# A change to a kernel

A Trainium2 kernel in raw Bass. Each change is traced through the code before it is run; then its result is given, and at the end why.

## The inputs

From the reference program:

~~~python
kernel_name = 'mk_cond_resid_d2_seqx_r4_b7c9f4'
_drawn_inputs = setup_inputs
def setup_inputs(seed: int=0):
    np.random.seed(seed)
    _w = jnp.asarray
    def _rec_inputs():
        import jax
        import jax.numpy as jnp
        _rk = jax.random.key(seed)
        x = -0.000125 + 0.9999 * jax.random.normal(jax.random.fold_in(_rk, 1), (32, 256, 256), jnp.float32)
        _lenS = 256 - jax.random.randint(jax.random.fold_in(_rk, 7), (32,), 0, max(1, 256 // 4) + 1, jnp.int32)
        _lenS2 = 256 - jax.random.randint(jax.random.fold_in(_rk, 8), (32,), 0, max(1, 256 // 4) + 1, jnp.int32)
        cond_1024 = 0.00782532 + 1.00527 * jax.random.normal(jax.random.fold_in(_rk, 11), (32, 256), jnp.float32)
        return (x, cond_1024)
    x, cond_1024 = _rec_inputs()
    def _L0_cond_setup():
        import jax, jax.numpy as jnp
        import numpy as np
        INV_SQRT2 = 0.7071067811865476
        key = jax.random.key(seed)
        k1, k2, k3, k4 = jax.random.split(key, 4)
        B, N, d = (8, 1024, 256)
        scale = 1.0 / np.sqrt(d)
        return {'v': jax.random.normal(k1, (B, N, d), dtype=jnp.float32), 'q_pool': jax.random.normal(k2, (B, d), dtype=jnp.float32), 'W1': jax.random.normal(k3, (d, d), dtype=jnp.float32) * scale, 'b1': jnp.zeros((d,), dtype=jnp.float32), 'W2': jax.random.normal(k4, (d, d), dtype=jnp.float32) * scale, 'b2': jnp.zeros((d,), dtype=jnp.float32)}
    _L0_cond_all = _L0_cond_setup()
    _L0_cond_in = {k: v for k, v in _L0_cond_all.items() if k in ('W1', 'b1', 'W2', 'b2')}
    del _L0_cond_all
    def _L1_cond_setup():
        import jax, jax.numpy as jnp
        import numpy as np
        N, T, D, H = (64, 128, 256, 256)
        key = jax.random.key(seed)
        k1, k2, k3, k4 = jax.random.split(key, 4)
        x = jax.random.normal(k1, (N, T, D), dtype=jnp.float32)
        h0 = jax.random.normal(k2, (N, H), dtype=jnp.float32)
        Wx = jax.random.normal(k3, (D, H), dtype=jnp.float32) / np.sqrt(D)
        Wh = jax.random.normal(k4, (H, H), dtype=jnp.float32) / np.sqrt(H)
        b = jnp.zeros((H,), dtype=jnp.float32)
        return {'x': x, 'h0': h0, 'Wx': Wx, 'Wh': Wh, 'b': b}
    _L1_cond_all = _L1_cond_setup()
    _L1_cond_in = {k: v for k, v in _L1_cond_all.items() if k in ('Wx', 'Wh', 'b')}
    del _L1_cond_all
    return {'x': x, 'cond_1024': cond_1024, 'L0_cond_W1': _L0_cond_in['W1'], 'L0_cond_b1': _L0_cond_in['b1'], 'L0_cond_W2': _L0_cond_in['W2'], 'L0_cond_b2': _L0_cond_in['b2'], 'L1_cond_Wx': _L1_cond_in['Wx'], 'L1_cond_Wh': _L1_cond_in['Wh'], 'L1_cond_b': _L1_cond_in['b']}
def setup_inputs(seed=0):
    import zlib
    import numpy as np
    out = dict(_drawn_inputs(seed))
    spreads = {'L0_cond_b1': (0.0, 0.8), 'L0_cond_b2': (0.0, 0.8), 'L1_cond_b': (0.0, 0.475)}
    factors = {}
    for name, (base, spread) in spreads.items():
        noise = np.random.default_rng([zlib.crc32(name.encode()), seed]).standard_normal(out[name].shape)
        drawn = base * np.exp(spread * noise) if base else spread * noise
        out[name] = jnp.asarray(drawn.astype(out[name].dtype))
    for name, factor in factors.items():
        out[name] = (out[name] * factor).astype(out[name].dtype)
    return out
~~~

## The kernel

This version passes the check below.

~~~python
from contextlib import ExitStack
import concourse.bass as bass
from concourse import mybir
F32 = mybir.dt.float32
BF16 = mybir.dt.bfloat16
F16 = mybir.dt.float16
ALU = mybir.AluOpType
ACT = mybir.ActivationFunctionType
AX = mybir.AxisListType.X
P = 128
DMA = 16
I32 = mybir.dt.int32
EXPONENT = 0x7F000000
def build(nc, x, w1_cond, w2, wx, wh, b_rows, out):
    CHUNKS, HALVES, N = x.shape[1:]
    D = HALVES * P
    B = w1_cond.shape[2] - D - 2
    CS = N // B
    T = CHUNKS * CS
    assert (B, D, T, CS) == (32, 256, 256, 16)
    BLOCKS = [(0, 0), (0, 1), (1, 1), (1, 0)]
    SPLIT = 3 * P
    with ExitStack() as ctx:
        def sb(name, shape, dt=F32):
            return ctx.enter_context(nc.sbuf_tensor(name, shape, dt))
        def sem(name):
            return ctx.enter_context(nc.semaphore(name))
        w1_t = sb("w1_t", [P, HALVES, D + B + 2])
        w2_t = sb("w2_t", [P, HALVES, D])
        wx_sb = sb("wx_sb", [P, HALVES, D])
        wh_floor = sb("wh_floor", [P, 1 + HALVES * D])
        wh_sb = wh_floor[:, 1:]
        half_b = sb("half_b", [P, HALVES, 2])
        ones = sb("ones", [P, P], BF16)
        small = sb("small", [P, P], BF16)
        largest = sb("largest", [P, 1])
        scale_t = sb("scale_t", [P, 1])
        unscale = sb("unscale", [P, 1])
        wh_a = sb("wh_a", [P, SPLIT], F16)
        wh_b = sb("wh_b", [P, SPLIT], F16)
        wh_last = sb("wh_last", [P, P])
        h0 = sb("h0", [P, HALVES, B])
        scales = sb("scales", [P, 256], BF16)
        gate_consts = sb("gate_consts", [P, 2])
        gate_terms = sb("gate_terms", [P, 2])
        b_parts = sb("b_parts", [P, D])
        z = sb("z", [P, HALVES, B])
        tanh_z = sb("tanh_z", [P, HALVES, B])
        silu2 = sb("silu2", [P, HALVES, B])
        g_t = sb("g_t", [P, HALVES, B])
        x1 = sb("x1", [P, CHUNKS, HALVES, N])
        h_t = sb("h_t", [P, CHUNKS, HALVES, N])
        h1 = sb("h1", [P, 2, HALVES, B], F16)
        h2 = sb("h2", [P, 2, HALVES, B], F16)
        banks = [[ctx.enter_context(nc.psum_tensor(f"banks_{s}{e}", [P, HALVES, 512], F32)) for e in range(2)]
                 for s in range(2)]
        bank = [[[b[:, m, :] for m in range(HALVES)] for b in slot] for slot in banks]
        pre = [[[b[:, 0:N // 2].rearrange("p (s b) -> p s b", b=B) for b in parity] for parity in slot]
               for slot in bank]
        scale_ps = bank[1][1][1][:, 256:257]
        COPIES = 4
        z_ps = [[bank[1][0][m][:, 256 + layer * P:256 + (layer + 1) * P].rearrange("p (n b) -> p n b", b=B)
                 for m in range(HALVES)] for layer in range(2)]
        b_loaded = sem("b_loaded")
        w1_loaded = [sem(f"w1_loaded_{k}") for k in range(HALVES)]
        w2_loaded = sem("w2_loaded")
        wx_loaded = sem("wx_loaded")
        wh_loaded = sem("wh_loaded")
        x_first_loaded = sem("x_first_loaded")
        x_loaded = [sem(f"x_loaded_{c}") for c in range(CHUNKS)]
        ones_ready = sem("ones_ready")
        half_b_ready = sem("half_b_ready")
        b_cleared = sem("b_cleared")
        b_ready = sem("b_ready")
        floor_ready = sem("floor_ready")
        small_ready = sem("small_ready")
        consts_ready = sem("consts_ready")
        largest_ready = sem("largest_ready")
        scale_product = sem("scale_product")
        unscale_ready = sem("unscale_ready")
        scale_ready = sem("scale_ready")
        h0_ready = sem("h0_ready")
        scales_ready = sem("scales_ready")
        terms_ready = sem("terms_ready")
        wh_a_ready = sem("wh_a_ready")
        wh_b_ready = sem("wh_b_ready")
        wh_last_ready = sem("wh_last_ready")
        z1_product = sem("z1_product")
        z2_product = sem("z2_product")
        z_ready = sem("z_ready")
        tanh_z1_ready = sem("tanh_z1_ready")
        tanh_z2_ready = sem("tanh_z2_ready")
        silu_ready = sem("silu_ready")
        g_ready = sem("g_ready")
        x1_ready = sem("x1_ready")
        pre_ready = [sem(f"pre_ready_{m}") for m in range(HALVES)]
        h1_ready = [sem(f"h1_ready_{m}") for m in range(HALVES)]
        h_ready = sem("h_ready")
        h2_ready = [sem(f"h2_ready_{m}") for m in range(HALVES)]
        out_ready = sem("out_ready")
        out_stored = sem("out_stored")
        STORES = [(c, 0, CS, (c + 1) * CS // 2) for c in range(CHUNKS - 1)]
        STORES += [(CHUNKS - 1, 0, 8, T // 2 - 4), (CHUNKS - 1, 8, 4, T // 2 - 2), (CHUNKS - 1, 12, 2, T // 2 - 1),
                   (CHUNKS - 1, 14, 2, T // 2)]
        FIRST = N // 2
        BIAS_AT = {7: (0, 0), 8: (0, 1), 11: (1, 0), 12: (1, 1)}
        def high_half(tile):
            return tile.bitcast(BF16).rearrange("p (n two) -> p n two", two=2)[:, :, 1]
        block = ctx.enter_context(nc.Block())
        @block.sync
        def _(sp):
            sp.dma_start(w1_t[:, 0, :], w1_cond[:, 0, :]).then_inc(w1_loaded[0], DMA)
            sp.dma_start(wh_sb, wh).then_inc(wh_loaded, DMA)
            sp.dma_start(w2_t[:], w2).then_inc(w2_loaded, DMA)
            sp.dma_start(x1[:, 0, :, 0:FIRST], x[:, 0, :, 0:FIRST]).then_inc(x_first_loaded, DMA)
            sp.dma_start(wx_sb[:], wx).then_inc(wx_loaded, DMA)
            sp.dma_start(x1[:, 0, :, FIRST:N], x[:, 0, :, FIRST:N]).then_inc(x_loaded[0], DMA)
            sp.wait_ge(w2_loaded, DMA)
            sp.wait_ge(wx_loaded, DMA)
            for c in range(1, CHUNKS):
                sp.dma_start(x1[:, c, :, :], x[:, c, :, :]).then_inc(x_loaded[c], DMA)
            for c, first, steps, count in STORES:
                sp.wait_ge(out_ready, count)
                cols = slice(first * B, (first + steps) * B)
                sp.dma_start(out[:, c, :, cols], h_t[:, c, :, cols]).then_inc(out_stored, DMA)
            sp.wait_ge(out_stored, DMA * len(STORES))
        @block.gpsimd
        def _(pool):
            nc.gpsimd.memset(b_parts[:], 0.0).then_inc(b_cleared, 1)
        @block.scalar
        def _(act):
            act.dma_start(w1_t[:, 1, :], w1_cond[:, 1, :]).then_inc(w1_loaded[1], DMA)
            act.wait_ge(b_cleared, 1)
            act.dma_start(b_parts[32:97:32, :], b_rows).then_inc(b_loaded, DMA)
            act.wait_ge(half_b_ready, 1)
            for m in range(HALVES):
                act.wait_ge(z1_product, m + 1)
                nc.scalar.activation(tanh_z[:, m, :], z_ps[0][m][:, 0, :], ACT.Tanh, bias=half_b[:, m, 0:1],
                                     scale=0.5).then_inc(tanh_z1_ready, 1)
                nc.scalar.activation(z[:, m, :], z_ps[0][m][:, 0, :], ACT.Identity, bias=w1_t[:, m, D + B:D + B + 1])\
                    .then_inc(z_ready, 1)
            act.wait_ge(unscale_ready, 1)
            unscale_reg = act.alloc_register("unscale_reg")
            act.reg_load(unscale_reg, unscale[0:1, 0:1].bitcast(I32))
            for m in range(HALVES):
                act.wait_ge(z2_product, m + 1)
                nc.scalar.activation(tanh_z[:, m, :], z_ps[1][m][:, 0, :], ACT.Tanh, bias=half_b[:, m, 1:2],
                                     scale=0.25).then_inc(tanh_z2_ready, 1)
            for t in range(T):
                c, s = t // CS, t % CS
                z_t = banks[c % 2][s % 2][:, :, s // 2 * B:(s // 2 + 1) * B]
                act.wait_ge(pre_ready[0], t + 1)
                if t < T - 1:
                    nc.scalar.activation(h1[:, t % 2, 0, :], z_t[:, 0, :], ACT.Tanh, scale=unscale_reg).then_inc(h1_ready[0], 1)
                act.wait_ge(pre_ready[1], t + 1)
                nc.scalar.activation(h_t[:, c, :, s * B:(s + 1) * B], z_t, ACT.Tanh,
                                     scale=unscale_reg).then_inc(h_ready, 1)
                if t < T - 1:
                    nc.scalar.activation(h1[:, t % 2, 1, :], z_t[:, 1, :], ACT.Tanh, scale=unscale_reg).then_inc(h1_ready[1], 1)
        @block.tensor
        def _(pe):
            def warm_up(n, into):
                for _ in range(n):
                    nc.tensor.matmul(into[:, 256:256 + P], ones[:], ones[:], start=True, stop=True)
            def gate_layer(layer, w_t, operand, product, loaded):
                for m in range(HALVES):
                    for k in range(HALVES):
                        if m == 0 and loaded:
                            pe.wait_ge(loaded[k], DMA)
                        done = nc.tensor.matmul(z_ps[layer][m], w_t[:, k, m * P:(m + 1) * P],
                                                operand[:, k, :].unsqueeze(1).to_broadcast([P, COPIES, B]),
                                                start=(k == 0), stop=(k == HALVES - 1))
                    done.then_inc(product, 1)
            def lay_bias(c, e, m, opens=True):
                nc.tensor.matmul(pre[c % 2][e][m], high_half(b_parts[:, m * P:(m + 1) * P]), scales[:],
                                 start=opens, stop=False, skip_group_check=True)
            def lay_input(i):
                c, part = i // 16, i // 8 % 2
                e, k, m = (i % 2, i // 4 % 2, i // 2 % 2) if part else (i // 4 % 2, i // 2 % 2, i % 2)
                steps = slice(part * CS // 4, (part + 1) * CS // 4)
                moving = x1[:, c, k, :].rearrange("p (s e b) -> p s e b", e=2, b=B)[:, steps, e, :]
                return nc.tensor.matmul(pre[c % 2][e][m][:, steps, :], wx_sb[:, k, m * P:(m + 1) * P], moving,
                                        start=False, stop=False, skip_group_check=True)
            def block_of(weights, k, m):
                at = BLOCKS.index((k, m)) * P
                return weights[:, at:at + P]
            def recur(t, m, weights, h_part, start=False, stop=False):
                s = t % CS
                return nc.tensor.matmul(pre[t // CS % 2][s % 2][m][:, s // 2, :], weights, h_part,
                                        start=start, stop=stop, skip_group_check=True)
            pe.wait_ge(ones_ready, 1)
            warm_up(23, bank[1][1][0])
            gate_layer(0, w1_t, w1_t[:, :, D:D + B], z1_product, w1_loaded)
            pe.wait_ge(small_ready, 1)
            pe.wait_ge(largest_ready, 1)
            nc.tensor.matmul(scale_ps, small[:], high_half(largest[:]), start=True, stop=True).then_inc(scale_product, 1)
            warm_up(8, bank[1][1][0])
            pe.wait_ge(w2_loaded, DMA)
            pe.wait_ge(silu_ready, 1)
            gate_layer(1, w2_t, silu2, z2_product, None)
            pe.wait_ge(wh_loaded, DMA)
            pe.wait_ge(h0_ready, 1)
            for m in range(HALVES):
                for k in range(HALVES):
                    recur(0, m, block_of(wh_sb, k, m), h0[:, k, :], start=(k == 0))
            pe.wait_ge(scales_ready, 2)
            pe.wait_ge(b_ready, 2)
            lay_bias(0, 0, 0, opens=False)
            lay_bias(0, 0, 1, opens=False)
            lay_bias(0, 1, 0)
            lay_bias(0, 1, 1)
            pe.wait_ge(wx_loaded, DMA)
            for m in range(HALVES):
                for k in range(HALVES):
                    pe.wait_ge(x1_ready, k + 1)
                    done = lay_input(2 * k + m)
                done.then_inc(pre_ready[m], 1)
            def fill(t):
                c, s = t // CS + 1, t % CS
                if c < CHUNKS and s in BIAS_AT:
                    lay_bias(c, *BIAS_AT[s])
                if t == 0:
                    for i in range(4, 8):
                        pe.wait_ge(x1_ready, i // 2 + 1)
                        lay_input(i)
                elif t + 7 < CHUNKS * CS:
                    i = t + 7
                    pe.wait_ge(x1_ready, (i // 4 * 2 + i % 2 if i // 8 % 2 else i // 2) + 1)
                    lay_input(i)
                if t >= T - 7:
                    warm_up(4, bank[0][0][0])
            for t in range(T):
                if t > 0:
                    h1_last, h2_last = h1[:, (t - 1) % 2, :, :], h2[:, (t - 1) % 2, :, :]
                    h_last = h_t[:, (t - 1) // CS, 1, (t - 1) % CS * B:((t - 1) % CS + 1) * B]
                    pe.wait_ge(h1_ready[0], t)
                    if t == 1:
                        pe.wait_ge(wh_a_ready, 1)
                        pe.wait_ge(wh_b_ready, 1)
                        pe.wait_ge(wh_last_ready, 1)
                    for m in range(HALVES):
                        for weights in (wh_a, wh_b):
                            recur(t, m, block_of(weights, 0, m), h1_last[:, 0, :])
                    pe.wait_ge(h_ready, t)
                    recur(t, 0, wh_last[:], h_last)
                    pe.wait_ge(h2_ready[0], t)
                    recur(t, 0, block_of(wh_a, 0, 0), h2_last[:, 0, :], stop=True).then_inc(pre_ready[0], 1)
                    recur(t, 1, block_of(wh_a, 0, 1), h2_last[:, 0, :])
                    pe.wait_ge(h1_ready[1], t)
                    for weights in (wh_a, wh_b):
                        recur(t, 1, block_of(weights, 1, 1), h1_last[:, 1, :])
                    pe.wait_ge(h2_ready[1], t)
                    recur(t, 1, block_of(wh_a, 1, 1), h2_last[:, 1, :], stop=True).then_inc(pre_ready[1], 1)
                fill(t)
        @block.vector
        def _(dve):
            def scale(p):
                c, part = p // 8, p // 4 % 2
                e, k = (p % 2, p // 2 % 2) if part else (p // 2 % 2, p % 2)
                if p == 0:
                    dve.wait_ge(x_first_loaded, DMA)
                if p % 8 == (0 if c else 4):
                    dve.wait_ge(x_loaded[c], DMA)
                steps = slice(part * CS // 4, (part + 1) * CS // 4)
                cols = x1[:, c, k, :].rearrange("p (s e b) -> p s e b", e=2, b=B)[:, steps, e, :]
                nc.vector.tensor_tensor(cols, cols, g_t[:, k, :].unsqueeze(1).to_broadcast([P, CS // 4, B]), ALU.mult)\
                    .then_inc(x1_ready, 1)
            def add_out(t):
                c, cols = t // CS, slice(t % CS * B, (t % CS + 2) * B)
                nc.vector.scalar_tensor_tensor(out=h_t[:, c, :, cols], in0=x1[:, c, :, cols], scalar=unscale[:],
                                               in1=h_t[:, c, :, cols], op0=ALU.mult, op1=ALU.add)\
                    .then_inc(out_ready, 1)
            nc.vector.memset(ones[:], 1.0).then_inc(ones_ready, 1)
            nc.vector.memset(small[:], 2.0 ** -12).then_inc(small_ready, 1)
            nc.vector.memset(wh_floor[:, 0:1], 2.0 ** -27).then_inc(floor_ready, 1)
            nc.vector.memset(gate_consts[:, 0:1], 0.5).then_inc(consts_ready, 1)
            nc.vector.memset(gate_consts[:, 1:2], 2.5).then_inc(consts_ready, 1)
            for k in range(HALVES):
                dve.wait_ge(w1_loaded[k], DMA)
            nc.vector.tensor_scalar(half_b[:], w1_t[:, :, D + B:], 0.5, None, ALU.mult).then_inc(half_b_ready, 1)
            dve.wait_ge(b_loaded, DMA)
            nc.vector.tensor_tensor(b_parts[64:97, :], b_parts[64:97, :], high_half(b_parts[64:97, :]), ALU.subtract)\
                .then_inc(b_ready, 1)
            dve.wait_ge(b_ready, 1)
            nc.vector.tensor_tensor(b_parts[96:97, :], b_parts[96:97, :], high_half(b_parts[96:97, :]), ALU.subtract)\
                .then_inc(b_ready, 1)
            dve.wait_ge(floor_ready, 1)
            dve.wait_ge(wh_loaded, DMA)
            nc.vector.tensor_reduce(largest[:], wh_floor[:, 0:1 + SPLIT], AX, ALU.max, apply_absolute_value=True)\
                .then_inc(largest_ready, 1)
            dve.wait_ge(z_ready, HALVES)
            dve.wait_ge(tanh_z1_ready, HALVES)
            nc.vector.scalar_tensor_tensor(out=silu2[:], in0=tanh_z[:], scalar=1.0, in1=z[:],
                                           op0=ALU.add, op1=ALU.mult).then_inc(silu_ready, 1)
            dve.wait_ge(scale_product, 1)
            nc.vector.tensor_scalar(unscale[:].bitcast(I32), scale_ps.bitcast(I32), EXPONENT, None,
                                    ALU.bitwise_and).then_inc(unscale_ready, 1)
            nc.vector.tensor_scalar(scale_t[:].bitcast(I32), scale_ps.bitcast(I32), EXPONENT, EXPONENT,
                                    ALU.bitwise_and, ALU.bitwise_xor).then_inc(scale_ready, 1)
            dve.wait_ge(scale_ready, 1)
            nc.vector.tensor_scalar(h0[:], w1_t[:, :, D:D + B], scale_t[:], None, ALU.mult).then_inc(h0_ready, 1)
            nc.vector.tensor_scalar(scales[:, 0:P], ones[:], scale_t[:], None, ALU.mult).then_inc(scales_ready, 1)
            nc.vector.tensor_scalar(scales[:, P:], ones[:], scale_t[:], None, ALU.mult).then_inc(scales_ready, 1)
            dve.wait_ge(consts_ready, 2)
            nc.vector.tensor_scalar(gate_terms[:], gate_consts[:], scale_t[:], None, ALU.mult).then_inc(terms_ready, 1)
            nc.vector.tensor_scalar(wh_a[:], wh_sb[:, 0:SPLIT], scale_t[:], None, ALU.mult).then_inc(wh_a_ready, 1)
            dve.wait_ge(terms_ready, 1)
            dve.wait_ge(tanh_z2_ready, HALVES)
            nc.vector.tensor_scalar(g_t[:], tanh_z[:], gate_terms[:, 0:1], gate_terms[:, 1:2], ALU.mult, ALU.add)\
                .then_inc(g_ready, 1)
            dve.wait_ge(g_ready, 1)
            for p in range(4):
                scale(p)
            nc.vector.tensor_scalar(wh_last[:], wh_sb[:, SPLIT:], scale_t[:], None, ALU.mult).then_inc(wh_last_ready, 1)
            dve.wait_ge(wh_a_ready, 1)
            nc.vector.scalar_tensor_tensor(out=wh_b[:], in0=wh_sb[:, 0:SPLIT], scalar=scale_t[:], in1=wh_a[:],
                                           op0=ALU.mult, op1=ALU.subtract).then_inc(wh_b_ready, 1)
            scale(4)
            for t in range(T):
                c, s = t // CS, t % CS
                cols = slice(s * B, (s + 1) * B)
                for m in range(HALVES if t < T - 1 else 0):
                    dve.wait_ge(h1_ready[1] if m else h_ready, t + 1)
                    nc.vector.tensor_tensor(h2[:, t % 2, m, :], h_t[:, c, m, cols], h1[:, t % 2, m, :],
                                            ALU.subtract).then_inc(h2_ready[m], 1)
                if t == 0:
                    scale(5)
                elif t % 2 == 1 and (t + 11) // 2 < 8 * CHUNKS:
                    scale((t + 11) // 2)
                elif t % 2 == 0:
                    add_out(t - 2)
            dve.wait_ge(h2_ready[1], T - 1)
            dve.wait_ge(h_ready, T)
            add_out(T - 2)
def kernel(**inputs):
    import numpy as np
    import concourse.bacc as bacc
    from concourse.bass_utils import run_bass_kernel_spmd
    def halves_apart(a):
        return np.asarray(a).reshape(2, P, -1).transpose(1, 0, 2)
    steps, features = inputs["x"].shape[1:]
    x = np.transpose(inputs["x"], (2, 1, 0)).reshape(2, P, steps // 16, -1)
    gate_b = np.stack([inputs["L0_cond_b1"], inputs["L0_cond_b2"]], axis=1)
    w1_cond = np.concatenate([np.transpose(inputs["L0_cond_W1"]), np.transpose(inputs["cond_1024"]), gate_b], axis=1)
    b = np.asarray(inputs["L1_cond_b"])
    wh = np.asarray(inputs["L1_cond_Wh"]).reshape(2, P, 2, P)
    laid = {
        "x": x.transpose(1, 2, 0, 3),
        "w1_cond": halves_apart(w1_cond),
        "w2": halves_apart(np.transpose(inputs["L0_cond_W2"])),
        "wx": halves_apart(inputs["L1_cond_Wx"]),
        "wh": np.concatenate([wh[0, :, 0], wh[0, :, 1], wh[1, :, 1], wh[1, :, 0]], axis=1),
        "b_rows": np.stack([b, b, b]),
    }
    nc = bacc.Bacc("TRN2", target_bir_lowering=False, num_devices=1)
    arrays, args = {}, []
    for name, a in laid.items():
        a = np.ascontiguousarray(a)
        arrays[f"in_{name}"] = a
        args.append(nc.dram_tensor(f"in_{name}", a.shape, mybir.dt.from_np(a.dtype), kind="ExternalInput").ap())
    args.append(nc.dram_tensor("out_dram", laid["x"].shape, F32, kind="ExternalOutput").ap())
    build(nc, *args)
    r = run_bass_kernel_spmd(nc, [arrays], core_ids=[0])
    made = r.results[0]["out_dram"].transpose(2, 0, 1, 3).reshape(features, steps, -1)
    return np.ascontiguousarray(np.transpose(made, (2, 1, 0)))
~~~

## The check

Each version is built for the chip and then run in the instruction-level simulator with its race detector on. The run must end, and the outputs must be finite and agree with the reference within bounds. A version can fail by a data race, a semaphore race, a deadlock, NaN or inf, wrong values, a read of memory that it has not written, or a refusal by the build. The simulator fills memory that was never written with NaN and refuses most reads of bytes that still belong to an earlier tile. The race detector takes semaphore waits and drains, with what follows from them, as order. Queue order serves between TensorE's matmuls and transposes, except in the row-tile case below; on another engine it does not order a compute instruction's write after an earlier compute instruction's read, whatever the distance. It also counts as data races, when nothing orders them, two engines on one PSUM bank and 32-partition quadrant, reads included; two matmuls from different row tiles of one tiling mode into one bank and quadrant; and two Pool instructions in which different Q7 cores both read or both write the same 16 partitions, the cores being counted from each operand's start partition. A wait on an engine's compute instruction covers its earlier compute instructions. Most reads of SBUF or PSUM bytes last written under another tensor's name are refused, padding included.

## Change 1, to the kernel above

~~~diff
--- before.py
+++ after.py
@@ -45,7 +45,9 @@
         gate_terms = sb("gate_terms", [P, 2])
         b_parts = sb("b_parts", [P, D])
         z = sb("z", [P, HALVES, B])
+        table_t = sb("table_t", [P, 1])
         tanh_z = sb("tanh_z", [P, HALVES, B])
+        tanh_z2 = sb("tanh_z2", [P, HALVES, B])
         silu2 = sb("silu2", [P, HALVES, B])
         g_t = sb("g_t", [P, HALVES, B])
         x1 = sb("x1", [P, CHUNKS, HALVES, N])
@@ -59,8 +61,8 @@
                for slot in bank]
         scale_ps = bank[1][1][1][:, 256:257]
         COPIES = 4
-        z_ps = [[bank[1][0][m][:, 256 + layer * P:256 + (layer + 1) * P].rearrange("p (n b) -> p n b", b=B)
-                 for m in range(HALVES)] for layer in range(2)]
+        z_ps = [[bank[1 - layer][layer][m][:, 256:256 + P].rearrange("p (n b) -> p n b", b=B) for m in range(HALVES)]
+                for layer in range(2)]
         b_loaded = sem("b_loaded")
         w1_loaded = [sem(f"w1_loaded_{k}") for k in range(HALVES)]
         w2_loaded = sem("w2_loaded")
@@ -101,7 +103,7 @@
         out_stored = sem("out_stored")
         STORES = [(c, 0, CS, (c + 1) * CS // 2) for c in range(CHUNKS - 1)]
         STORES += [(CHUNKS - 1, 0, 8, T // 2 - 4), (CHUNKS - 1, 8, 4, T // 2 - 2), (CHUNKS - 1, 12, 2, T // 2 - 1),
-                   (CHUNKS - 1, 14, 2, T // 2)]
+                   (CHUNKS - 1, 14, 1, T // 2), (CHUNKS - 1, 15, 1, T // 2 + 1)]
         FIRST = N // 2
         BIAS_AT = {7: (0, 0), 8: (0, 1), 11: (1, 0), 12: (1, 1)}
         def high_half(tile):
@@ -132,6 +134,8 @@
             act.dma_start(w1_t[:, 1, :], w1_cond[:, 1, :]).then_inc(w1_loaded[1], DMA)
             act.wait_ge(b_cleared, 1)
             act.dma_start(b_parts[32:97:32, :], b_rows).then_inc(b_loaded, DMA)
+            act.wait_ge(consts_ready, 2)
+            nc.scalar.activation(table_t[:], gate_consts[:, 0:1], ACT.Tanh)
             act.wait_ge(half_b_ready, 1)
             for m in range(HALVES):
                 act.wait_ge(z1_product, m + 1)
@@ -144,8 +148,12 @@
             act.reg_load(unscale_reg, unscale[0:1, 0:1].bitcast(I32))
             for m in range(HALVES):
                 act.wait_ge(z2_product, m + 1)
-                nc.scalar.activation(tanh_z[:, m, :], z_ps[1][m][:, 0, :], ACT.Tanh, bias=half_b[:, m, 1:2],
+                nc.scalar.activation(tanh_z2[:, m, :], z_ps[1][m][:, 0, :], ACT.Tanh, bias=half_b[:, m, 1:2],
                                      scale=0.25).then_inc(tanh_z2_ready, 1)
+            act.wait_ge(wh_loaded, DMA)
+            act.wait_ge(scale_ready, 1)
+            nc.scalar.activation(wh_a[:], wh_sb[:, 0:SPLIT], ACT.Copy, scale=scale_t[:]).then_inc(wh_a_ready, 1)
+            nc.scalar.activation(wh_last[:], wh_sb[:, SPLIT:], ACT.Copy, scale=scale_t[:]).then_inc(wh_last_ready, 1)
             for t in range(T):
                 c, s = t // CS, t % CS
                 z_t = banks[c % 2][s % 2][:, :, s // 2 * B:(s // 2 + 1) * B]
@@ -162,15 +170,10 @@
             def warm_up(n, into):
                 for _ in range(n):
                     nc.tensor.matmul(into[:, 256:256 + P], ones[:], ones[:], start=True, stop=True)
-            def gate_layer(layer, w_t, operand, product, loaded):
-                for m in range(HALVES):
-                    for k in range(HALVES):
-                        if m == 0 and loaded:
-                            pe.wait_ge(loaded[k], DMA)
-                        done = nc.tensor.matmul(z_ps[layer][m], w_t[:, k, m * P:(m + 1) * P],
-                                                operand[:, k, :].unsqueeze(1).to_broadcast([P, COPIES, B]),
-                                                start=(k == 0), stop=(k == HALVES - 1))
-                    done.then_inc(product, 1)
+            def gate_pass(layer, k, m, w_t, operand, copies=COPIES):
+                return nc.tensor.matmul(z_ps[layer][m][:, 0:copies, :], w_t[:, k, m * P:(m + 1) * P],
+                                        operand[:, k, :].unsqueeze(1).to_broadcast([P, copies, B]),
+                                        start=(k == 0), stop=(k == HALVES - 1), skip_group_check=True)
             def lay_bias(c, e, m, opens=True):
                 nc.tensor.matmul(pre[c % 2][e][m], high_half(b_parts[:, m * P:(m + 1) * P]), scales[:],
                                  start=opens, stop=False, skip_group_check=True)
@@ -190,14 +193,24 @@
                                         start=start, stop=stop, skip_group_check=True)
             pe.wait_ge(ones_ready, 1)
             warm_up(23, bank[1][1][0])
-            gate_layer(0, w1_t, w1_t[:, :, D:D + B], z1_product, w1_loaded)
-            pe.wait_ge(small_ready, 1)
-            pe.wait_ge(largest_ready, 1)
-            nc.tensor.matmul(scale_ps, small[:], high_half(largest[:]), start=True, stop=True).then_inc(scale_product, 1)
-            warm_up(8, bank[1][1][0])
+            for m in range(HALVES):
+                for k in range(HALVES):
+                    if m == 0:
+                        pe.wait_ge(w1_loaded[k], DMA)
+                    done = gate_pass(0, k, m, w1_t, w1_t[:, :, D:D + B])
+                done.then_inc(z1_product, 1)
             pe.wait_ge(w2_loaded, DMA)
-            pe.wait_ge(silu_ready, 1)
-            gate_layer(1, w2_t, silu2, z2_product, None)
+            for k in range(HALVES):
+                pe.wait_ge(silu_ready, k + 1)
+                for m in range(HALVES):
+                    done = gate_pass(1, k, m, w2_t, silu2, copies=1 if k else COPIES)
+                    if k == HALVES - 1:
+                        done.then_inc(z2_product, 1)
+                if k == 0:
+                    pe.wait_ge(small_ready, 1)
+                    pe.wait_ge(largest_ready, 1)
+                    nc.tensor.matmul(scale_ps, small[:], high_half(largest[:]), start=True, stop=True)\
+                        .then_inc(scale_product, 1)
             pe.wait_ge(wh_loaded, DMA)
             pe.wait_ge(h0_ready, 1)
             for m in range(HALVES):
@@ -207,14 +220,14 @@
             pe.wait_ge(b_ready, 2)
             lay_bias(0, 0, 0, opens=False)
             lay_bias(0, 0, 1, opens=False)
-            lay_bias(0, 1, 0)
-            lay_bias(0, 1, 1)
             pe.wait_ge(wx_loaded, DMA)
             for m in range(HALVES):
                 for k in range(HALVES):
                     pe.wait_ge(x1_ready, k + 1)
                     done = lay_input(2 * k + m)
                 done.then_inc(pre_ready[m], 1)
+            lay_bias(0, 1, 0)
+            lay_bias(0, 1, 1)
             def fill(t):
                 c, s = t // CS + 1, t % CS
                 if c < CHUNKS and s in BIAS_AT:
@@ -265,8 +278,8 @@
                 cols = x1[:, c, k, :].rearrange("p (s e b) -> p s e b", e=2, b=B)[:, steps, e, :]
                 nc.vector.tensor_tensor(cols, cols, g_t[:, k, :].unsqueeze(1).to_broadcast([P, CS // 4, B]), ALU.mult)\
                     .then_inc(x1_ready, 1)
-            def add_out(t):
-                c, cols = t // CS, slice(t % CS * B, (t % CS + 2) * B)
+            def add_out(t, steps=2):
+                c, cols = t // CS, slice(t % CS * B, (t % CS + steps) * B)
                 nc.vector.scalar_tensor_tensor(out=h_t[:, c, :, cols], in0=x1[:, c, :, cols], scalar=unscale[:],
                                                in1=h_t[:, c, :, cols], op0=ALU.mult, op1=ALU.add)\
                     .then_inc(out_ready, 1)
@@ -284,34 +297,37 @@
             dve.wait_ge(b_ready, 1)
             nc.vector.tensor_tensor(b_parts[96:97, :], b_parts[96:97, :], high_half(b_parts[96:97, :]), ALU.subtract)\
                 .then_inc(b_ready, 1)
+            def silu(m):
+                dve.wait_ge(z_ready, m + 1)
+                dve.wait_ge(tanh_z1_ready, m + 1)
+                nc.vector.scalar_tensor_tensor(out=silu2[:, m, :], in0=tanh_z[:, m, :], scalar=1.0, in1=z[:, m, :],
+                                               op0=ALU.add, op1=ALU.mult).then_inc(silu_ready, 1)
+            silu(0)
             dve.wait_ge(floor_ready, 1)
             dve.wait_ge(wh_loaded, DMA)
             nc.vector.tensor_reduce(largest[:], wh_floor[:, 0:1 + SPLIT], AX, ALU.max, apply_absolute_value=True)\
                 .then_inc(largest_ready, 1)
-            dve.wait_ge(z_ready, HALVES)
-            dve.wait_ge(tanh_z1_ready, HALVES)
-            nc.vector.scalar_tensor_tensor(out=silu2[:], in0=tanh_z[:], scalar=1.0, in1=z[:],
-                                           op0=ALU.add, op1=ALU.mult).then_inc(silu_ready, 1)
+            silu(1)
             dve.wait_ge(scale_product, 1)
+            nc.vector.tensor_scalar(scale_t[:].bitcast(I32), scale_ps.bitcast(I32), EXPONENT, EXPONENT,
+                                    ALU.bitwise_and, ALU.bitwise_xor).then_inc(scale_ready, 1)
             nc.vector.tensor_scalar(unscale[:].bitcast(I32), scale_ps.bitcast(I32), EXPONENT, None,
                                     ALU.bitwise_and).then_inc(unscale_ready, 1)
-            nc.vector.tensor_scalar(scale_t[:].bitcast(I32), scale_ps.bitcast(I32), EXPONENT, EXPONENT,
-                                    ALU.bitwise_and, ALU.bitwise_xor).then_inc(scale_ready, 1)
             dve.wait_ge(scale_ready, 1)
             nc.vector.tensor_scalar(h0[:], w1_t[:, :, D:D + B], scale_t[:], None, ALU.mult).then_inc(h0_ready, 1)
+            dve.wait_ge(consts_ready, 2)
+            nc.vector.tensor_scalar(gate_terms[:], gate_consts[:], scale_t[:], None, ALU.mult).then_inc(terms_ready, 1)
             nc.vector.tensor_scalar(scales[:, 0:P], ones[:], scale_t[:], None, ALU.mult).then_inc(scales_ready, 1)
             nc.vector.tensor_scalar(scales[:, P:], ones[:], scale_t[:], None, ALU.mult).then_inc(scales_ready, 1)
-            dve.wait_ge(consts_ready, 2)
-            nc.vector.tensor_scalar(gate_terms[:], gate_consts[:], scale_t[:], None, ALU.mult).then_inc(terms_ready, 1)
-            nc.vector.tensor_scalar(wh_a[:], wh_sb[:, 0:SPLIT], scale_t[:], None, ALU.mult).then_inc(wh_a_ready, 1)
             dve.wait_ge(terms_ready, 1)
-            dve.wait_ge(tanh_z2_ready, HALVES)
-            nc.vector.tensor_scalar(g_t[:], tanh_z[:], gate_terms[:, 0:1], gate_terms[:, 1:2], ALU.mult, ALU.add)\
-                .then_inc(g_ready, 1)
-            dve.wait_ge(g_ready, 1)
-            for p in range(4):
-                scale(p)
-            nc.vector.tensor_scalar(wh_last[:], wh_sb[:, SPLIT:], scale_t[:], None, ALU.mult).then_inc(wh_last_ready, 1)
+            for m in range(HALVES):
+                dve.wait_ge(tanh_z2_ready, m + 1)
+                nc.vector.tensor_scalar(g_t[:, m, :], tanh_z2[:, m, :], gate_terms[:, 0:1], gate_terms[:, 1:2],
+                                        ALU.mult, ALU.add).then_inc(g_ready, 1)
+                dve.wait_ge(g_ready, m + 1)
+                scale(m)
+            scale(2)
+            scale(3)
             dve.wait_ge(wh_a_ready, 1)
             nc.vector.scalar_tensor_tensor(out=wh_b[:], in0=wh_sb[:, 0:SPLIT], scalar=scale_t[:], in1=wh_a[:],
                                            op0=ALU.mult, op1=ALU.subtract).then_inc(wh_b_ready, 1)
@@ -330,8 +346,10 @@
                 elif t % 2 == 0:
                     add_out(t - 2)
             dve.wait_ge(h2_ready[1], T - 1)
+            dve.wait_ge(pre_ready[0], T)
+            add_out(T - 2, steps=1)
             dve.wait_ge(h_ready, T)
-            add_out(T - 2)
+            add_out(T - 1, steps=1)
 def kernel(**inputs):
     import numpy as np
     import concourse.bacc as bacc
~~~

### Trace

1. The hunks, in order.
 - `table_t` [P,1] and `tanh_z2` [P,2,32] are added in SBUF.
 - `z_ps` becomes `bank[1 - layer][layer][m][:, 256:384]`: layer 0 in bank[1][0], layer 1 in bank[0][1].
 - `STORES` ends with two one-step stores at counts 128 and 129.
 - ScalarE gains a Tanh into `table_t`; its second gate tanh goes to `tanh_z2`; it takes over `wh_a` and `wh_last`.
 - On TensorE, `gate_layer` becomes `gate_pass`. Layer 1 runs k outer, with the scale matmul inside and one copy at k=1. `warm_up(8)` goes, and the two `lay_bias(0, 1, m)` move after the first inputs.
 - On VectorE, `silu` is split per half, `scale_t` precedes `unscale`, `gate_terms` moves up, `g_t` is made per half, and `add_out` takes `steps`.

2. Space and names. The additions are 4 + 256 bytes per partition. The large tensors are `x1` and `h_t`, each 16*2*512*4 = 65536 bytes, so there is ample room. No call of `gate_layer` remains. `table_t` is never read. Its input `gate_consts[:, 0:1]` is covered by `act.wait_ge(consts_ready, 2)`, and both memsets sit at the head of the VectorE stream, before any wait.

3. Layer 0 of the gate. For m=0, TensorE waits `w1_loaded[0]` and then `[1]`, and m=1 follows in its queue. `z1_product` reaches 1 and then 2. ScalarE reads bank[1][0][0] after 1 while TensorE writes bank[1][0][1]. Each `banks_` tensor is [P,2,512] fp32, two 2 KiB banks, so the halves are separate banks and there is no collision.

4. Layer 1, k=0. `pe.wait_ge(silu_ready, 1)` is met by `silu(0)`, which waits `z_ready` >= 1 and `tanh_z1_ready` >= 1. TensorE then writes bank[0][1][0] and [0][1][1]. Could ScalarE still be reading layer 0, m=1? It would be in bank[1][0][1], a different bank.

5. Layer 1, k=1. It writes `z_ps[1][m][:, 0:1, :]` with start False. Does the k=0 sum survive the scale matmul's start between them? By the Trainium skill's PSUM page, first_mm clears bits only in the output's bank and the quadrants written; `scale_ps` is in bank[1][1][1]. The bits of bank[0][1][m] stay set, so copy 0 accumulates. Copies 1 to 3 hold half sums, but ScalarE reads only `z_ps[1][m][:, 0, :]`. The missing stop there is under `skip_group_check=True`. `z2_product` rises on k=1 only, to 2.

6. Is there a wait cycle? VectorE runs `silu(0)`, reduces `largest`, runs `silu(1)`, then waits `scale_product`. TensorE does layer 1 k=0 after `silu(0)`, then waits `largest_ready`, issues the scale product, then waits `silu_ready` 2. `silu(1)` needs only ScalarE's layer 0 work. ScalarE then waits `unscale_ready`, which follows `scale_product`, so nothing loops back. `z2_product` needs `silu_ready` 2, already ahead of that point.

7. The overwrites of shared scratch. Previously `tanh_z` was written twice; now layer 2 has `tanh_z2`, so `silu(m)` reads `tanh_z` with no later writer. `silu2` halves are disjoint and each is read after its count.

8. Layer 1 now lies in bank[0][1], which `lay_bias(0, 1, m)` opens with start True. Are ScalarE's reads finished? TensorE now reaches these matmuls after `pe.wait_ge(x1_ready, k + 1)` with k=1, so count 2. Count 2 comes from `scale(1)`, after `dve.wait_ge(tanh_z2_ready, 2)`. Both ScalarE reads are thereby ordered. The earlier `recur(0, ...)` and `lay_bias(0, 0, m)` write bank[0][0], where ScalarE reads nothing yet.

9. Does moving the bias break the values? The first four inputs are i=0..3: part 0, e=0, hence bank[0][0]. Inputs 4..7 have e=1 and are laid in `fill(0)`, after the opening bias. After `pre_ready[m]` reaches 1, ScalarE reads bank[0][0] while TensorE works in bank[0][1]. The waits on `scales_ready` 2 and `b_ready` 2 still precede.

10. `scale_ps` has two VectorE readers. The later one is now `unscale`, before `h0`; `pe.wait_ge(h0_ready, 1)` covers both. The next write of bank[1][1][1] is at t=12. Bank[1][0] reopens at t=7, long after ScalarE's layer 0 reads, through `h1_ready`.

11. Gate terms. `gate_terms` follows waits on `scale_ready` and `consts_ready` 2, and its reader waits `terms_ready`. For m=0, `g_t[:, 0, :]` is written, `g_ready` 1 is awaited, and `scale(0)` has e=0, k=0. For m=1, `scale(1)` has k=1 after `g_ready` 2. `scale(2)` and `scale(3)` have e=1 and k=0, 1. Counts 1..4 of `x1_ready` keep their meanings.

12. ScalarE weights. Is `wh_sb` loaded and `scale_t` ready? The lines `act.wait_ge(wh_loaded, DMA)` and `act.wait_ge(scale_ready, 1)` say so. The `wh_b` op waits `wh_a_ready`, now a cross-engine wait, and TensorE at t=1 waits all three weights. Value: a power-of-two multiply is exact and the fp16 rounding gives the high part; `wh_b` is computed from whatever `wh_a` holds. Operands: the Trainium skill's ScalarE page gives scale as a per-partition [128,1] pointer operand, SBUF in and out. It does not say whether the builder takes Copy with a tensor scale; no printed line opposes it.

13. `unscale` is read by `reg_load` after its own wait. VectorE's first use in `add_out(0)` at t=2 follows `h_ready` waits, which follow ScalarE's wait on `unscale_ready`.

14. The tail. In the loop, even t from 2 to 254 gives 127 calls, covering steps 0..253. `add_out(254, steps=1)` makes 128 and `add_out(255, steps=1)` makes 129, matching `STORES`. `pre_ready[0]` gets one initial increment plus 255, total T=256, so the wait can be met.

15. Does TensorE still read `h_t` at step 254 when it is overwritten? Only `recur(t, 0, wh_last[:], h_last)` reads it, at t=255, issued before the matmul carrying `pre_ready[0]` = 256. The same TensorE point follows `h_ready` 255, so the ScalarE write is covered. VectorE's own read for h2 is covered by `dve.wait_ge(h2_ready[1], T - 1)`. ScalarE concurrently writes step 255, other columns. That step is touched only after `h_ready` 256. The store of step 14 in the chunk reads 32 columns disjoint from the last add.

16. Weighing. No unordered pair, unmet count or changed value was found. The riskiest new access is the start matmul over bank[0][1] after ScalarE's gate reads, closed by `x1_ready` 2 through `tanh_z2_ready` 2. The remaining doubt is the builder's handling of Copy with a tensor scale. The version is expected to pass.

Verdict before the run: it passes the check (chance of passing: 90 in 100).

### Result

The version passed the check. It also gave the right result on a Trainium2 chip.

## Why change 1 passed

A near version failed with a data race:

~~~text
RaceCondition: Single-core race (core 0)
WRITE(h_t) without proper synchronization with prior op READ(h_t) which is PE instruction #2925, but this WRITE is only synchronized with PE instructions through #2916.
Prior Instruction I-5891 :  PE Matmult wait:S[h_ready]>=255 out=[dt.float32@banks_11_set+224:[[1024, 128], [1, 32]]] in=[dt.float32@h_t_set+16320:[[16384, 128], [1, 32]], dt.float32@wh_last_set:[[128, 128], [1, 128]]] start_tensor_calc=False stop_tensor_calc=False tile_size=(128, 128) tile_position=(0, 0) 
[cut]
~~~

From that version to this one:

~~~diff
--- before.py
+++ after.py
@@ -347,4 +347,5 @@
                     add_out(t - 2)
             dve.wait_ge(h2_ready[1], T - 1)
+            dve.wait_ge(pre_ready[0], T)
             add_out(T - 2, steps=1)
             dve.wait_ge(h_ready, T)
~~~

The easiest place to break is the new one-step add at the tail. `add_out(T - 2, steps=1)` overwrites step 254 of `h_t`, while TensorE's `recur(t, 0, wh_last[:], h_last)` at t=255 reads its half 1. `dve.wait_ge(h2_ready[1], T - 1)` counts only VectorE's own subtractions, so it says nothing of that matmul.

In the near version the message names the pair: the matmul waits `S[h_ready]>=255` and reads `h_t_set+16320`. That is 15*1024 + 512 + 14*32: chunk 15, half 1, step 14. It is PE instruction #2925, with the write ordered only through #2916.

The added `dve.wait_ge(pre_ready[0], T)` needs count 256: one increment from the first inputs plus 255 in the loop. The last is carried by a matmul issued after the `wh_last` one. The Trainium skill states that matmuls complete in program order, and the check's rule is that a wait on an engine's compute instruction covers its earlier compute instructions.

The kernel before the change was protected by `dve.wait_ge(h_ready, T)` ahead of its two-step add: ScalarE's last `h_t` write waits `pre_ready[1]` at 256, which is later still in TensorE's queue.

The trace in hindsight. The forecast was right. Step 15 decided it: it found the `h_last` reader at t=255 and closed it with `pre_ready[0]` = 256, which is what the near version lacked. Step 14's count of 127 + 2 = 129 holds.

Step 9 is false in "After `pre_ready[m]` reaches 1, ScalarE reads bank[0][0] while TensorE works in bank[0][1]". For m=0, TensorE next lays inputs 1 and 3 into bank[0][0][1]. ScalarE reads bank[0][0][0], a separate bank, so nothing collides.

Step 12 left open whether the builder takes Copy with a tensor scale; the pass and the right result on the chip settle that it does here.

To carry over. When a final in-place update is split so that part of it runs earlier, list every engine that still reads those columns and check that the earlier part waits, directly or through another engine's wait, on a semaphore raised by each reader or, for a compute reader, by a later compute instruction of the reader's engine or behind an explicit drain of that engine, since a wait on the writer's own engine does not cover a TensorE read.
